# A change to a kernel

A Trainium2 kernel in raw Bass. Each change is traced through the code before it is run; then its result is given, and at the end why.

## The inputs

From the reference program:

~~~python
kernel_name = 'mk_decoder_postln_d1_seqx_r4_4b5d56'
~~~

The reference program's inputs, by name, type and shape:

~~~text
x: float32 [4, 1024, 256]
ctx_1024: float32 [4, 154, 256]
L0_attn_W_attn: float32 [256, 768]
L0_attn_b_attn: float32 [768]
L0_attn_W_proj: float32 [256, 256]
L0_attn_b_proj: float32 [256]
L0_attn_omega: float32 [16, 128]
L0_xattn_W_attn: float32 [256, 768]
L0_xattn_b_attn: float32 [768]
L0_xattn_W_proj: float32 [256, 256]
L0_xattn_b_proj: float32 [256]
L0_ffn_router_weight: float32 [16, 256]
L0_ffn_e_bias: float32 [16]
L0_ffn_gate_w: float32 [16, 128, 256]
L0_ffn_up_w: float32 [16, 128, 256]
L0_ffn_down_w: float32 [16, 256, 128]
L0_ffn_sh_gate_w: float32 [256, 256]
L0_ffn_sh_up_w: float32 [256, 256]
L0_ffn_sh_down_w: float32 [256, 256]
~~~

## The kernel

This version passes the check below. Parts that the changes do not touch are left out, as marked.

~~~python
from contextlib import ExitStack
import concourse.bass as bass
from concourse import mybir
F32 = mybir.dt.float32
BF16 = mybir.dt.bfloat16
F32R = mybir.dt.float32r
ALU = mybir.AluOpType
ACT = mybir.ActivationFunctionType
AX = mybir.AxisListType
B, T, C = 4, 1024, 256
HEADS, HD = 16, 16
FEAT = 128
MEM = 154
EXPERTS, SHARED, INNER = 16, 2, 128
# ... lines 15 to 17 left out
DEN_EPS = 1e-6
P = 128
TILE = 512
HALVES = T // TILE
CT = C // P
TB = TILE // P
QUADS = HEADS // 4
NQ = B * QUADS
BLOCKS = T // P
V1 = HD + 1
VW = 4 * V1
PARTS = 3
LEFT = ((0, 3, 0, 1), (3, 2, 1, 1), (5, 1, 2, 1))
RIGHT = ((0, 3, 0, 3), (3, 2, 0, 2), (5, 1, 0, 1))
SIX = 6
STACK = SIX * HD
STACK1 = STACK + PARTS
START = 1
BIG = 3.0e38
# ... lines 37 to 44 stand in the diff
    def __exit__(self, *a):
        self.ctx.__exit__(*a)
# ... lines 47 to 54 stand in the diff
        self.held.append(self.nc.alloc_semaphore(f"{self.name}_{name}"))
        return self.held[-1]
    def chain_sem(self):
        self.held.append(self.nc.alloc_semaphore(f"{self.name}_chain"))
        self.chain = self.held[-1]
        return self.chain
    def start(self, eng):
        for sem in self.held:
            if sem is not self.chain:
                eng.sem_inc(sem, START)
    def sems(self, name, n):
        return [self.sem(f"{name}{i}") for i in range(n)]
    def block(self):
        return self.ctx.enter_context(self.nc.Block())
class Chain:
    def __init__(self, eng, sem):
        self.eng, self.sem, self.n = eng, sem, 0
    def restart(self):
        self.eng.sem_clear(self.sem)
        self.n = 0
    def link(self, ins):
        self.n += 1
        ins.then_inc(self.sem, 1)
        self.eng.wait_ge(self.sem, self.n)
QUAD_ROWS = 4 * HD
def load_stack(eng, dst, parts, quad, order, sem):
    for first, count, part, n in order:
        src = parts[part:part + n, bass.ds(quad * QUAD_ROWS, QUAD_ROWS)].rearrange("r (d h) t -> r d (h t)", d=HD)
# ... lines 83 to 93 stand in the diff
    n_tiles = B * C // P
    with Phase(nc, "pj") as ph:
        om = ph.sb("om", [HD, FEAT])
# ... lines 97 to 104 left out
        bias = ph.sb("bias", [P, 6])
        bias_v = ph.sb("bias_v", [P, C])
# ... lines 107 to 114 left out
        consts_in, chain_sem = ph.sem("consts_in"), ph.chain_sem()
# ... lines 116 to 124 left out
        qk_out = ph.sems("qk_out", HALVES * NS)
        v_out_sem = ph.sems("v_out", 2)
# ... lines 127 to 133 left out
        n_out = ph.sems("n_out", 2)
        n_consts = 4
        blk = ph.block()
        def load_x(eng, b, half):
            eng.dma_start(x[:, half], xT[bass.ds(b * C, C), half * TILE:(half + 1) * TILE]
                          .rearrange("(a p) t -> p a t", p=P)).then_inc(x_in[half], 16)
# ... lines 140 to 145 stand in the diff
            sp.dma_start(select[:, :, :], io["select"]).then_inc(consts_in, 16)
            def batch_row(b):
                for half in range(HALVES):
                    cols = slice(half * TILE, (half + 1) * TILE)
                    for s in range(NS):
                        sp.wait_ge(qk_split[s % 2], b * (HALVES * NS // 2) + half * (NS // 2) + s // 2 + 1 + START)
                        sp.dma_start(out[s // CT][:, bass.ds(b * C + (s % CT) * P, P), cols].rearrange("r c t -> c r t"), parts[:, half * NS + s]).then_inc(qk_out[half * NS + s], 16)
                    sp.wait_ge(v_full, b * HALVES + half + 1 + START)
                    for t in range(TB):
                        rows = v_out.rearrange("(i t) w -> i t w", t=T)[bass.ds(b * QUADS, QUADS),
                                                                        half * TILE + t * P:half * TILE + (t + 1) * P]
                        sp.dma_start(rows.rearrange("g t w -> t g w"),
                                     v[:, half, t].rearrange("p (g h) d -> p g (h d)", g=QUADS)).then_inc(v_out_sem[half], 16)
                    sp.wait_ge(n_split, b * HALVES + half + 1 + START)
                    sp.dma_start(io["norms"][:, bass.ds(b * 2 * HEADS, 2 * HEADS), cols].rearrange("n h t -> h n t"),
                                 n_parts[:, half]).then_inc(n_out[half], 16)
            for half in range(HALVES):
# ... lines 163 to 170 stand in the diff
            for half in range(HALVES):
                sp.wait_ge(v_out_sem[half], 16 * TB * B + START)
                sp.wait_ge(n_out[half], 16 * B + START)
        @blk.tensor
        def _(pe):
            pe.wait_ge(w_split, 1 + START)
            with pe.Fori(0, B) as b:
                for half in range(HALVES):
                    n = b * HALVES + half
                    pe.wait_ge(x_split, n + 1 + START)
                    for s in range(NS):
                        pe.wait_ge(qk_full[s % 2], b * (HALVES * NS // 2) + half * (NS // 2) + s // 2 + START)
                        cols = slice(s * P, (s + 1) * P)
# ... lines 184 to 253 left out
        def _(dve):
# ... lines 255 to 267 left out
            with dve.Fori(0, B) as b:
                chain.restart()
                for half in range(HALVES):
# ... lines 271 to 280 left out
                    for t in range(TB):
                        last = nc.vector.tensor_tensor(v[:, half, t, :, 0:HD],
# ... lines 283 to 286 left out
                    dve.wait_ge(n_out[half], b * 16 + START)
                    chain.link(nc.vector.tensor_copy(n_parts[:, half, 0], ps_n[:, :]))
                    chain.link(nc.vector.tensor_tensor(n_rest[:, :], ps_n[:, :], n_parts[:, half, 0], ALU.subtract))
# ... lines 290 to 305 stand in the diff
        att = ph.sb("att", [P, 2, 4, P])
        stateT = ph.sb("stateT", [P, FEAT])
        state = ph.sb("state", [P, P])
        y = ph.sb("y", [P, SLOTS, T])
        ps_kT, ps_qT, ps_k, ps_att = (ph.ps(n, [P, 4, P]) for n in ("ps_kT", "ps_qT", "ps_k", "ps_att"))
        ps_y = ph.ps("ps_y", [P, TILE])
# ... lines 312 to 325 stand in the diff
        def state_step(kk, pr, c):
            return kk * (SLOTS * (BLOCKS - 1)) + pr * (BLOCKS - 1) + c
        blk = ph.block()
        @blk.sync
        def _(sp):
            ph.start(sp)
            for first, count, part, n in RIGHT:
                src = io["omega_parts"][part:part + n]
# ... lines 334 to 359 stand in the diff
            pe.wait_ge(cleared, 3 + START)
            def features(kk, pr, c):
                if c == 0:
                    pe.wait_ge(landed[pr], kk * (16 * LOADS) + 16 * LOADS + START)
                cols = slice(c * P, (c + 1) * P)
# ... lines 365 to 429 left out
            def quad(kk, pr, following):
                for c in range(BLOCKS - 1):
                    exps(kk, pr, c + 1)
                    if c < BLOCKS - 2:
                        exp_k(kk, pr, c + 1)
                if following is not None:
                    exps(*following, 0)
                    exp_k(*following, 0)
# ... lines 438 to 445 left out
        def _(dve):
            nc.vector.memset(omega[STACK:STACK1, :], 1.0).then_inc(cleared, 1)
# ... lines 448 to 457 stand in the diff
                            dve.wait_ge(stateT_ps, state_step(kk, pr, c) + 1 + START)
                            nc.vector.tensor_copy(stateT[:, :], ps_stateT[:, 0:FEAT]).then_inc(stateT_done, 1)
# ... lines 460 to 464 left out
def layernorm_stats(nc, dve, chain, z, stats, moments, var):
    for t in range(TB):
        ins = nc.vector.bn_stats(stats[:, t], z[:, t])
    chain.link(ins)
    for t in range(TB):
# ... lines 470 to 476 stand in the diff
    AHEAD = 1 if on else 2
# ... lines 478 to 491 stand in the diff
        xT = ph.sb("xT", [P, HALVES, CT, TILE])
        stats, moments = ph.sb("stats", [P, TB, 6]), ph.sb("moments", [P, TB, 2])
# ... lines 494 to 511 stand in the diff
            v = ph.sb("v", [P, 2, TB, HEADS, V1])
            ps_qk = ph.ps("ps_qk", [P, 2, TILE])
            ps_v = ph.ps("ps_v", [P, TB, C])
            qk_ps, v_ps, qk_first = ph.sem("qk_ps"), ph.sem("v_ps"), ph.sem("qk_first")
            qk_full = ph.sems("qk_full", 2)
            qk_split = ph.sems("qk_split", 2)
# ... lines 518 to 524 stand in the diff
            ps_s = ph.ps("ps_s", [P, TB, P])
# ... lines 526 to 533 stand in the diff
        def wait_summed(eng, n, behind):
            if not (isinstance(n, int) and n < behind):
# ... lines 536 to 583 stand in the diff
                        load_inputs(sp, b, half)
                    sp.wait_ge(normed[half], b + 1 + START)
                    sp.dma_start(xo_d[bass.ds(b * T + half * TILE, TILE)].rearrange("(n p) c -> p n c", p=P),
                                 xn[:, half]).then_inc(stored[half], 16)
                    cols = slice(half * TILE, (half + 1) * TILE)
# ... lines 589 to 593 left out
                    for s in range(NS):
                        sp.wait_ge(qk_split[s % 2], use(b, half, s) + 1 + START)
                        sp.dma_start(out[s // CT][:, bass.ds(b * C + (s % CT) * P, P), cols].rearrange("r c t -> c r t"), parts[:, s]).then_inc(qk_out[s], 16)
                    sp.wait_ge(v_full, tile(b, half) + 1 + START)
                    for t in range(TB):
                        rows = io["v"].rearrange("(i t) w -> i t w", t=T)[bass.ds(b * QUADS, QUADS),
# ... lines 600 to 608 stand in the diff
                    sp.wait_ge(v_out[half], 16 * TB * B + START)
                else:
                    sp.wait_ge(stored_T[half], 16 * B + START)
                    sp.wait_ge(scores_out[half], 16 * B + START)
            if on:
                for s in range(NS):
                    sp.wait_ge(qk_out[s], 16 * B * HALVES + START)
        @blk.gpsimd
        def _(pool):
            nc.gpsimd.memset(power[:, :], -0.5).then_inc(power_set, 1)
            pool.wait_ge(power_set, 1 + START)
            if not on:
                for e in range(W_SLOTS):
# ... lines 622 to 632 stand in the diff
            def root(b, half):
                pool.wait_ge(var_ready, tile(b, half) + 1 + START)
# ... lines 635 to 713 left out
        def _(act):
# ... lines 715 to 729 left out
            def row(b, first, more):
                for half in range(HALVES):
# ... lines 732 to 743 left out
                    if on:
                        for s in range(NS):
                            act.wait_ge(qk_ps, n * NS + s + 1 + START)
                            act.wait_ge(qk_out[s], n * 16 + START)
                            nc.scalar.activation(parts[:, s, 0], ps_qk[:, s % 2], ACT.Identity,
                                                 bias=bias_qk[:, s:s + 1]).then_inc(qk_first, 1)
                            act.wait_ge(qk_split[s % 2], n * (NS // 2) + START)
                            nc.scalar.activation(full[:, s], ps_qk[:, s % 2], ACT.Identity,
                                                 bias=bias_qk[:, s:s + 1]).then_inc(qk_full[s % 2], 1)
# ... lines 753 to 759 left out
        def _(dve):
            chain = Chain(dve, chain_sem)
            if on:
# ... lines 763 to 772 stand in the diff
            nc.vector.reciprocal(den[:, :], den[:, :]).then_inc(den_inv, 1)
            dve.wait_ge(consts_in, 16 * N_CONST + START)
# ... lines 775 to 803 left out
            def copy_v(b, half):
                dve.wait_ge(v_ps, tile(b, half) + 1 + START)
                dve.wait_ge(v_out[half], b * (16 * TB) + START)
                for t in range(TB):
                    last = nc.vector.tensor_tensor(v[:, half, t, :, 0:HD],
# ... lines 809 to 832 left out
    for half in range(HALVES):
# ... lines 834 to 844 left out
MAX_PIECES = [(j, t, n, n * BANK, min(MEM + (t + 1) * P, (n + 1) * BANK))
              for t in range(BLOCKS) for j in range(4) for n in range(-(-(MEM + (t + 1) * P) // BANK))]
PIECES = len(MAX_PIECES)
# ... lines 848 to 860 left out
def pieces_between(lead):
    steps = []
    for half, kind, kb, first, units in GROUPS_OF_QUAD:
# ... lines 864 to 872 left out
    through[-1] = PIECES
    return through
LAG = 2
# ... lines 876 to 893 stand in the diff
        neg_max = ph.sb("neg_max", [P, 4 * BLOCKS])
        max_rest = ph.sb("max_rest", [4 * BLOCKS, P])
        max_parts = ph.sb("max_parts", [4 * BLOCKS, 2, PARTS, P], BF16)
        ps_s = ph.ps("ps_s", [P, 2, 2, TILE])
        ps_m = ph.ps("ps_m", [P, MAX_BANKS, BANK])
# ... lines 899 to 905 stand in the diff
        turn = ph.sem("turn")
# ... lines 907 to 913 stand in the diff
        def after(b, g, n=1):
            nb, ng = b + (g + n) // QUADS, (g + n) % QUADS
# ... lines 916 to 918 left out
        def _(sp):
# ... lines 920 to 932 stand in the diff
                    sp.dma_start(q[g][STACK + part:STACK + part + 1].rearrange("a h t -> a (h t)"),
                                 max_parts[:, g % 2, part]).then_inc(max_in[g], 16)
            def batch_row(b, last):
                for g in range(QUADS):
                    if not (last and g == QUADS - 1):
                        maxima(*after(b, g))
                    if last:
                        for e in range(g * W_SLOTS // QUADS, (g + 1) * W_SLOTS // QUADS):
                            weights.load(sp, io, e)
# ... lines 942 to 957 stand in the diff
            pe.wait_ge(cleared, 2 + START)
            def piece(b, g, m):
                j, t, _, lo, hi = MAX_PIECES[m]
# ... lines 961 to 1017 left out
            def batch_row(b):
# ... lines 1019 to 1046 left out
                while waiting:
                    next_sums(QUADS - 1, step - 1)
            through = pieces_between(LEAD)
            for m in range(PIECES + LEAD):
# ... lines 1051 to 1056 stand in the diff
        @blk.scalar
        def _(act):
            def copy_half(b, g, half):
                act.wait_ge(summed, quad_before(b, g) * HALVES + half + 1 + START)
                act.wait_ge(stored[g % 2], b * (QUADS // 2 * 16) + g // 2 * 16 + START)
                nc.scalar.activation(y[:, g % 2, half * TILE:(half + 1) * TILE], ps_y[:, :], ACT.Copy).then_inc(y_done, 1)
            with act.Fori(0, B) as b:
                for g in range(QUADS):
                    for half, kind, kb, first, units in GROUPS_OF_QUAD:
                        for u in units:
                            s, slot = u % 2, prob_slot(g, u)
                            act.wait_ge(scored, quad_before(b, g) * UNITS + u + 1 + START)
                            if kind == "rest":
                                src, dst = ps_s[:, s, 0], prob[:, slot, 0]
# ... lines 1071 to 1091 left out
        def _(dve):
            chain = Chain(dve, chain_sem)
            chain.link(nc.vector.memset(piece_max[:, :, :, :], -BIG))
            nc.vector.memset(ps_y[:, :], 0.0)
            for i in range(SLOTS):
                chain.link(nc.vector.memset(km[i][STACK:STACK1, :, :], 0.0))
                nc.vector.memset(km[i][STACK:STACK1, :, 0:MEM], 1.0)
                nc.vector.memset(k[i][STACK:STACK1, :, :], 1.0).then_inc(cleared, 1)
                if i == 0:
                    dve.wait_ge(consts_in, 32 + START)
# ... lines 1102 to 1107 stand in the diff
                    dve.wait_ge(piece_ps, quad_before(b, g) * PIECES + m + 1 + START)
# ... lines 1109 to 1115 stand in the diff
                                        AX.X, ALU.max, negate=True).then_inc(max_done, 1)
                if after(b, g) is not None:
                    dve.wait_ge(max_done, quad_before(b, g) + 1 + START)
                    reduce_pieces(*after(b, g), 0, FIRST_PIECES)
                dve.wait_ge(max_ps, quad_before(b, g) + 1 + START)
                if g < 2:
                    dve.wait_ge(max_in[g + 2], b * (16 * PARTS) + START)
                else:
                    dve.wait_ge(max_in[g - 2], b * (16 * PARTS) + 16 * PARTS + START)
                to = max_parts[:, g % 2]
                chain.link(nc.vector.tensor_copy(to[:, 0], turned))
                chain.link(nc.vector.tensor_tensor(max_rest[:, :], turned, to[:, 0], ALU.subtract))
# ... lines 1128 to 1140 stand in the diff
ALLB = NT * TB
STEPS = NT * ALL_EXPERTS
SUMS = EXPERTS + 1
FIRST_BLOCKS = TB
W_SLOTS = 6
class Weights:
    def __init__(self, nc, ph):
        self.nc = nc
        self.raw = ph.sb("raw", [P, W_SLOTS, EXPERT_W])
        self.w_in = ph.sems("w_in", ALL_EXPERTS)
        self.hi_done, self.split = ph.sem("hi_done"), ph.sem("split")
    def add_parts(self, ph):
        self.hi, self.lo = ph.sb("hi", [P, ALL_EXPERTS, EXPERT_W], F32R), ph.sb("lo", [P, ALL_EXPERTS, EXPERT_W], F32R)
    def load(self, eng, io, e):
        if e >= 2 * W_SLOTS:
            eng.wait_ge(self.split, e - W_SLOTS + 1)
        eng.dma_start(self.raw[:, e % W_SLOTS], io["experts"][:, e]).then_inc(self.w_in[e], 16)
    def round_up(self, act, e):
        act.wait_ge(self.w_in[e], 16)
        self.nc.scalar.activation(self.hi[:, e], self.raw[:, e % W_SLOTS], ACT.Copy).then_inc(self.hi_done, 1)
    def remainder(self, pool, e):
        pool.wait_ge(self.hi_done, e + 1)
        self.nc.gpsimd.tensor_tensor(self.lo[:, e], self.raw[:, e % W_SLOTS], self.hi[:, e].bitcast(F32), ALU.subtract).then_inc(self.split, 1)
def experts(nc, io, weights):
# ... lines 1165 to 1167 left out
    with Phase(nc, "mo") as ph:
# ... lines 1169 to 1186 left out
        consts_in, chain_sem, power_set = ph.sem("consts_in"), ph.chain_sem(), ph.sem("power_set")
# ... lines 1188 to 1191 left out
        var_ready, rooted, normed, stored = (ph.sem(n) for n in ("var_ready", "rooted", "normed", "stored"))
# ... lines 1193 to 1204 left out
            def load_x(n):
                sp.dma_start(x[:, n % 2], io["x3"][tile_rows(n)].rearrange("(n p) c -> p n c", p=P)).then_inc(x_in[n], 16)
# ... lines 1207 to 1308 left out
        def _(dve):
# ... lines 1310 to 1395 left out
            def add_up(n, i):
# ... lines 1397 to 1404 left out
                else:
                    dve.wait_ge(added, n * SUMS + i)
                    for t in range(TB):
                        last = nc.vector.scalar_tensor_tensor(acc[:, t], ps_o[:, s, t], keep[:, n * TB + t, i - 1:i],
                                                              acc[:, t], ALU.mult, ALU.add)
                last.then_inc(added, 1)
            def close(n, following):
                dve.wait_ge(added, (n + 1) * SUMS)
                layernorm_stats(nc, dve, chain, acc, stats, moments, var).then_inc(var_ready, 1)
                if following:
                    multiply(following + 2)
                dve.wait_ge(rooted, n + 1)
                for t in range(TB):
                    last = ts(x[:, n % 2, t], acc[:, t], moments[:, t, 0:1], rstd[:, t:t + 1], ALU.subtract, ALU.mult)
                last.then_inc(normed, 1)
                if following:
                    rest(following + 2)
# ... lines 1422 to 1456 left out
SCRATCH = {
# ... lines 1458 to 1460 left out
    "score": ((B * T, EXPERTS), F32), "combine": ((B * T, EXPERTS), F32), "x2": ((B * T, C), F32), "x3": ((B * T, C), F32), "xT2": ((B * C, T), F32), "xT3": ((B * C, T), F32),
}
def decoder_layer(nc, io):
# ... lines 1464 to 1479 stand in the diff
            L0_ffn_sh_down_w):
    import numpy as np
    def rows(v, n):
# ... lines 1483 to 1487 left out
    ctx = np.asarray(ctx_1024)
# ... lines 1489 to 1492 left out
    heads = ctx.reshape(B, MEM, QUADS, 4, HD).transpose(0, 2, 1, 3, 4).reshape(NQ, MEM, 4, HD)
    mem = np.zeros((NQ, P, VW + P), np.float32)
    first = mem[:, :, 0:VW].reshape(NQ, P, 4, V1)
# ... lines 1496 to 1502 left out
    for n, (w, b, wo, bo) in enumerate(((L0_attn_W_attn, L0_attn_b_attn, L0_attn_W_proj, L0_attn_b_proj),
                                        (L0_xattn_W_attn, L0_xattn_b_attn, L0_xattn_W_proj, L0_xattn_b_proj)), 1):
# ... lines 1505 to 1537 left out
    io = {n: nc.dram_tensor(n, a.shape, mybir.dt.from_np(a.dtype), kind="ExternalInput").ap() for n, a in arrays.items()}
# ... lines 1539 to 1542 left out
~~~

## The check

Each version is built for the chip and then run in the instruction-level simulator with its race detector on. The run must end, and the outputs must be finite and agree with the reference within bounds. A version can fail by a data race, a semaphore race, a deadlock, NaN or inf, wrong values, a read of memory that it has not written, or a refusal by the build. The simulator fills memory that was never written with NaN and refuses most reads of bytes that still belong to an earlier tile. The race detector takes semaphore waits and drains, with what follows from them, as order. Queue order serves between TensorE's matmuls and transposes, except in the row-tile case below; on another engine it does not order a compute instruction's write after an earlier compute instruction's read, whatever the distance. It also counts as data races, when nothing orders them, two engines on one PSUM bank and 32-partition quadrant, reads included; two matmuls from different row tiles of one tiling mode into one bank and quadrant; and two Pool instructions in which different Q7 cores both read or both write the same 16 partitions, the cores being counted from each operand's start partition. A wait on an engine's compute instruction covers its earlier compute instructions. Most reads of SBUF or PSUM bytes last written under another tensor's name are refused, padding included.

## Change 1, to the kernel above

~~~diff
--- before.py
+++ after.py
@@ -37,8 +37,8 @@
 MEMR = MEM - P
 MEMW = P + 32
 class Phase:
-    def __init__(self, nc, name):
-        self.nc, self.name, self.ctx, self.held = nc, name, ExitStack(), []
+    def __init__(self, nc, name, side=None):
+        self.nc, self.name, self.ctx, self.held, self.side = nc, name, ExitStack(), [], side
         self.chain = None
     def __enter__(self):
         return self
@@ -47,8 +47,10 @@
         if a[0] is None:
             self.nc.clear_and_free_semaphores(self.held)
             self.nc.all_engine_barrier()
+    def close(self):
+        self.ctx.close()
     def sb(self, name, shape, dt=F32):
-        return self.ctx.enter_context(self.nc.sbuf_tensor(f"{self.name}_{name}", shape, dt))
+        return self.ctx.enter_context(self.nc.sbuf_tensor(f"{self.name}_{name}", shape, dt, side=self.side))
     def ps(self, name, shape, dt=F32):
         return self.ctx.enter_context(self.nc.psum_tensor(f"{self.name}_{name}", shape, dt))
     def sem(self, name):
@@ -83,11 +85,92 @@
         if n < count:
             src = src.broadcast_to([count, *src.shape[1:]])
         eng.dma_start(dst[first * HD:(first + count) * HD].rearrange("p h t -> p (h t)"), src).then_inc(sem, 16)
+class LinearInputs:
+    LOADS = 9
+    EARLY = 2
+    def __init__(self, whole):
+        self.landed = whole.sems("linear_landed", QUADS)
+    def place(self, ph):
+        self.q = [ph.sb(f"q{i}", [STACK1, 4, T], BF16) for i in range(QUADS)]
+        self.k = [ph.sb(f"k{i}", [STACK1, 4, T], BF16) for i in range(QUADS)]
+        self.v = [ph.sb(f"v{i}", [P, BLOCKS, VW]) for i in range(QUADS)]
+    def load(self, eng, io, b, g):
+        heads = bass.ds(b * HEADS + g * 4, 4)
+        for side, (dst, stored_parts) in enumerate(((self.q[g], io["q_parts"]), (self.k[g], io["k_parts"]))):
+            load_stack(eng, dst, stored_parts, b * QUADS + g, LEFT, self.landed[g])
+            eng.dma_start(dst[STACK:STACK1], io["norms"].rearrange("n (h s) t -> n h s t", s=2)[:, heads, side]).then_inc(self.landed[g], 16)
+        eng.dma_start(self.v[g][:, :, :], io["v"][bass.ds(b * (QUADS * T) + g * T, T)]
+                      .rearrange("(n p) w -> p n w", p=P)).then_inc(self.landed[g], 16)
+class SoftmaxInputs:
+    LOADS = 11
+    EARLY = 2
+    def __init__(self, whole):
+        self.landed = whole.sems("softmax_landed", QUADS)
+    def place(self, ph):
+        self.q = [ph.sb(f"q{i}", [STACK1, 4, T], BF16) for i in range(QUADS)]
+        self.k = [ph.sb(f"k{i}", [STACK1, 4, T], BF16) for i in range(QUADS)]
+        self.km = [ph.sb(f"km{i}", [STACK1, 4, MEMW], BF16) for i in range(QUADS)]
+        self.v = [ph.sb(f"v{i}", [P, BLOCKS, VW]) for i in range(QUADS)]
+        self.vm = [ph.sb(f"vm{i}", [P, VW + P]) for i in range(QUADS)]
+    def load(self, eng, io, b, g):
+        quad, landed = b * QUADS + g, self.landed[g]
+        load_stack(eng, self.q[g], io["q_parts"], quad, LEFT, landed)
+        load_stack(eng, self.k[g], io["k_parts"], quad, RIGHT, landed)
+        load_stack(eng, self.km[g], io["mem_parts"], quad, RIGHT, landed)
+        eng.dma_start(self.v[g][:, :, :], io["v"][bass.ds(b * (QUADS * T) + g * T, T)]
+                      .rearrange("(n p) w -> p n w", p=P)).then_inc(landed, 16)
+        eng.dma_start(self.vm[g][:, :], io["mem"][bass.ds(b * (QUADS * P) + g * P, P)]).then_inc(landed, 16)
+class CloseInputs:
+    LOADS = 5
+    def __init__(self, whole, stage):
+        self.stage = stage
+        self.consts_in = whole.sem(f"close{stage}_consts_in")
+        self.landed = whole.sems(f"close{stage}_landed", HALVES)
+        self.n_const = 6 if stage == 1 else 4
+    def place(self, ph):
+        self.w = ph.sb("w", [P, CT, C])
+        self.bias = ph.sb("bias", [P, TB, C])
+        self.ident = ph.sb("ident", [P, P])
+        self.y = ph.sb("y", [P, HALVES, CT, TILE])
+        self.inv = ph.sb("inv", [P, HALVES, CT, TILE])
+        self.x = ph.sb("x", [P, HALVES, TB, C])
+        if self.stage == 1:
+            self.w_qkv = ph.sb("w_qkv", [P, CT, 3 * C])
+            self.bias_qk = ph.sb("bias_qk", [P, 6])
+            self.bias_v = ph.sb("bias_v", [P, C])
+        else:
+            self.router = ph.sb("router", [P, CT, 32])
+    def load_consts(self, eng, io):
+        stage = self.stage
+        eng.dma_start(self.w[:, :, :], io[f"wo{stage}"].rearrange("(a p) n -> p a n", p=P)).then_inc(self.consts_in, 16)
+        eng.dma_start(self.bias[:, :, :], io[f"bo{stage}"]).then_inc(self.consts_in, 16)
+        eng.dma_start(self.ident[:, :], io["ident"]).then_inc(self.consts_in, 16)
+        if stage == 1:
+            eng.dma_start(self.w_qkv[:, :, :], io["w2"].rearrange("(a p) n -> p a n", p=P)).then_inc(self.consts_in, 16)
+            eng.dma_start(self.bias_qk[:, :], io["bT2"]).then_inc(self.consts_in, 16)
+            eng.dma_start(self.bias_v[:, :], io["bv2"]).then_inc(self.consts_in, 16)
+        else:
+            eng.dma_start(self.router[:, :, :], io["router"].rearrange("(a p) e -> p a e", p=P)).then_inc(self.consts_in, 16)
+    def load(self, eng, io, b, half):
+        cols = slice(half * TILE, (half + 1) * TILE)
+        for a in range(CT):
+            heads = bass.ds(b * HEADS + a * (HEADS // CT), HEADS // CT)
+            rows = io["y"].rearrange("(h r) t -> h r t", r=32)[heads, 0:HD, cols]
+            eng.dma_start(self.y[:, half, a], rows).then_inc(self.landed[half], 16)
+        for a in range(CT):
+            heads = io["inv"][bass.ds(b * HEADS + a * (HEADS // CT), HEADS // CT), cols]
+            eng.dma_start(self.inv[:, half, a], heads.unsqueeze(1).broadcast_to([HEADS // CT, HD, TILE])).then_inc(self.landed[half], 16)
+        eng.dma_start(self.x[:, half], io[f"x{self.stage}"][bass.ds(b * T + half * TILE, TILE)]
+                      .rearrange("(n p) c -> p n c", p=P)).then_inc(self.landed[half], 16)
+def den_rows(io, b):
+    return io["y"].rearrange("(h r) (s t) -> h r s t", r=32, t=P)[bass.ds(b * HEADS, HEADS), HD]
+def inv_rows(io, b):
+    return io["inv"].rearrange("h (s t) -> (h s) t", t=P)[bass.ds(b * P, P)]
 def three_passes(nc, out, left, right, start, stop):
     nc.tensor.matmul(out, left[0], right[1], start=start, stop=False)
     nc.tensor.matmul(out, left[1], right[0], start=False, stop=False)
     return nc.tensor.matmul(out, left[0], right[0], start=False, stop=stop)
-def project(nc, io):
+def project(nc, io, whole, linear):
     xT, w_d, bT_d, bv_d, v_out = io["xT1"], io["w1"], io["bT1"], io["bv1"], io["v"]
     out = (io["q_parts"], io["k_parts"])
     NS = 2 * CT
@@ -140,6 +223,7 @@
         @blk.sync
         def _(sp):
             ph.start(sp)
+            whole.start(sp)
             sp.dma_start(w[:, :, :], w_d.rearrange("(a p) n -> p a n", p=P)).then_inc(consts_in, 16)
             sp.dma_start(bias[:, :], bT_d).then_inc(consts_in, 16)
             sp.dma_start(bias_v[:, :], bv_d).then_inc(consts_in, 16)
@@ -163,8 +247,15 @@
                 load_x(sp, 0, half)
             sp.dma_start(om[:, :], io["omega"]).then_inc(keys_in, 16)
             sp.dma_start(mk[:, :, :], io["memT"].rearrange("(a p) s -> p a s", p=P)).then_inc(keys_in, 16)
-            with sp.Fori(0, B) as b:
+            for b in range(B):
                 batch_row(b)
+                if 1 <= b <= linear.EARLY:
+                    for sem in qk_out:
+                        sp.wait_ge(sem, 16 + START)
+                    for half in range(HALVES):
+                        sp.wait_ge(v_out_sem[half], 16 * TB + START)
+                        sp.wait_ge(n_out[half], 16 + START)
+                    linear.load(sp, io, 0, b - 1)
             sp.wait_ge(keys_out, 16 * (1 + PARTS) + START)
             for sem in qk_out:
                 sp.wait_ge(sem, 16 * B + START)
@@ -290,16 +381,15 @@
                     chain.link(nc.vector.tensor_copy(n_parts[:, half, 1], n_rest[:, :]))
                     nc.vector.tensor_tensor(n_parts[:, half, 2], n_rest[:, :], n_parts[:, half, 1],
                                             ALU.subtract).then_inc(n_split, 1)
-def linear_attention(nc, io):
+def linear_attention(nc, io, linear, closing):
     SLOTS = QUADS
     ROUNDS = NQ // SLOTS
     with Phase(nc, "la") as ph:
         omega = ph.sb("omega", [STACK1, FEAT], BF16)
         cap = ph.sb("cap", [P, 4, P])
         ident = ph.sb("ident", [P, P])
-        q = [ph.sb(f"q{i}", [STACK1, 4, T], BF16) for i in range(SLOTS)]
-        k = [ph.sb(f"k{i}", [STACK1, 4, T], BF16) for i in range(SLOTS)]
-        v = [ph.sb(f"v{i}", [P, BLOCKS, VW]) for i in range(SLOTS)]
+        q, k, v, landed = linear.q, linear.k, linear.v, linear.landed
+        den = ph.sb("den", [P, P])
         phi_kT = ph.sb("phi_kT", [P, 2, 4, P])
         phi_qT = ph.sb("phi_qT", [P, 2, 4, P])
         phi_k = ph.sb("phi_k", [P, 2, 4, FEAT])
@@ -312,14 +402,14 @@
         ps_stateT = ph.ps("ps_stateT", [P, TILE])
         ps_state = ph.ps("ps_state", [P, TILE])
         consts_in, cleared = ph.sem("consts_in"), ph.sem("cleared")
-        landed = ph.sems("landed", SLOTS)
+        den_in, den_inv, inv_out, chain_sem = ph.sem("den_in"), ph.sem("den_inv"), ph.sem("inv_out"), ph.chain_sem()
         kT_ps, qT_ps, k_ps, att_ps, y_ps, stateT_ps, state_ps = (
             ph.sem(n) for n in ("kT_ps", "qT_ps", "k_ps", "att_ps", "y_ps", "stateT_ps", "state_ps"))
         kT_done, qT_done, k_done, att_done, stateT_done, state_done = (
             ph.sem(n) for n in ("kT_done", "qT_done", "k_done", "att_done", "stateT_done", "state_done"))
         y_done = ph.sems("y_done", SLOTS)
         stored = ph.sems("stored", SLOTS)
-        LOADS = 9
+        LOADS = linear.LOADS
         N_CONST = 5
         def step(kk, pr, c):
             return kk * (SLOTS * BLOCKS) + pr * BLOCKS + c
@@ -334,26 +424,31 @@
                 sp.dma_start(omega[first * HD:(first + count) * HD, :], src).then_inc(consts_in, 16)
             sp.dma_start(cap[:, :, :], io["cap"]).then_inc(consts_in, 16)
             sp.dma_start(ident[:, :], io["ident"]).then_inc(consts_in, 16)
-            def load(kk, pr):
-                heads = bass.ds(kk * HEADS + pr * 4, 4)
-                for side, (dst, stored_parts) in enumerate(((q[pr], io["q_parts"]), (k[pr], io["k_parts"]))):
-                    load_stack(sp, dst, stored_parts, kk * SLOTS + pr, LEFT, landed[pr])
-                    sp.dma_start(dst[STACK:STACK1], io["norms"].rearrange("n (h s) t -> n h s t", s=2)[:, heads, side]).then_inc(landed[pr], 16)
-                sp.dma_start(v[pr][:, :, :], io["v"][bass.ds(kk * (SLOTS * T) + pr * T, T)]
-                             .rearrange("(n p) w -> p n w", p=P)).then_inc(landed[pr], 16)
             def around(kk, more):
                 for pr in range(SLOTS):
                     sp.wait_ge(y_done[pr], kk * BLOCKS + BLOCKS + START)
                     sp.dma_start(io["y"][bass.ds(kk * (SLOTS * P) + pr * P, P)], y[:, pr]).then_inc(stored[pr], 16)
                     if more:
-                        load(kk + 1, pr)
-            for pr in range(SLOTS):
-                load(0, pr)
+                        linear.load(sp, io, kk + 1, pr)
+                    elif pr == 0:
+                        sp.wait_ge(inv_out, 16 + START)
+                        closing.load_consts(sp, io)
+                        for half in range(HALVES):
+                            closing.load(sp, io, 0, half)
+                if more:
+                    for pr in range(SLOTS):
+                        sp.wait_ge(stored[pr], kk * 16 + 16 + START)
+                    sp.dma_start(den[:, :], den_rows(io, kk)).then_inc(den_in, 16)
+                    sp.wait_ge(den_inv, kk + 1 + START)
+                    sp.dma_start(inv_rows(io, kk), den[:, :]).then_inc(inv_out, 16)
+            for pr in range(linear.EARLY, SLOTS):
+                linear.load(sp, io, 0, pr)
             with sp.Fori(0, ROUNDS - 1) as kk:
                 around(kk, True)
             around(ROUNDS - 1, False)
             for pr in range(SLOTS):
                 sp.wait_ge(stored[pr], ROUNDS * 16 + START)
+            sp.wait_ge(inv_out, (ROUNDS - 1) * 16 + START)
         @blk.tensor
         def _(pe):
             pe.wait_ge(consts_in, 16 * N_CONST + START)
@@ -448,10 +543,17 @@
             nc.vector.memset(ps_y[:, :], 0.0).then_inc(cleared, 1)
             nc.vector.memset(ps_stateT[:, :], 0.0).then_inc(cleared, 1)
             dve.wait_ge(consts_in, 16 * N_CONST + START)
-            with dve.Fori(0, ROUNDS) as kk:
+            chain = Chain(dve, chain_sem)
+            for kk in range(ROUNDS):
                 for pr in range(SLOTS):
                     dve.wait_ge(stored[pr], kk * 16 + START)
                     for c in range(BLOCKS):
+                        if kk and pr == 0 and c == BLOCKS // 2:
+                            dve.wait_ge(den_in, kk * 16 + START)
+                            chain.link(nc.vector.tensor_scalar(den[:, :], den[:, :], DEN_EPS * FEAT, None, ALU.add))
+                            if kk > 1:
+                                dve.wait_ge(inv_out, (kk - 1) * 16 + START)
+                            nc.vector.reciprocal(den[:, :], den[:, :]).then_inc(den_inv, 1)
                         dve.wait_ge(att_ps, step(kk, pr, c) + 1 + START)
                         nc.vector.tensor_tensor(att[:, c % 2], ps_att[:, :, :], cap[:, :, :], ALU.min).then_inc(att_done, 1)
                         if c < BLOCKS - 1:
@@ -470,7 +572,7 @@
         ins = nc.vector.bn_aggr(moments[:, t], stats[:, t])
     chain.link(ins)
     return nc.vector.tensor_scalar(var[:, :], moments[:, :, 1], LN_EPS, None, ALU.add)
-def close_attention(nc, io, stage, weights=None):
+def close_attention(nc, io, stage, closing, softmax=None, weights=None):
     x_d, xo_d = io[f"x{stage}"], io[f"x{stage + 1}"]
     eps = DEN_EPS * FEAT if stage == 1 else 0.0
     on = stage == 1
@@ -478,14 +580,10 @@
     out = (io["q_parts"], io["k_parts"])
     NS = 2 * CT
     with Phase(nc, f"cl{stage}") as ph:
-        w = ph.sb("w", [P, CT, C])
-        bias = ph.sb("bias", [P, TB, C])
-        ident = ph.sb("ident", [P, P])
-        den = ph.sb("den", [P, T * B * HEADS // P])
-        y = ph.sb("y", [P, HALVES, CT, TILE])
-        inv = ph.sb("inv", [P, HALVES, CT, TILE])
+        w, bias, ident, y, inv, x = closing.w, closing.bias, closing.ident, closing.y, closing.inv, closing.x
+        consts_in, landed = closing.consts_in, closing.landed
+        den = ph.sb("den", [P, P])
         yn = ph.sb("yn", [P, HALVES, CT, TILE])
-        x = ph.sb("x", [P, HALVES, TB, C])
         xb = ph.sb("xb", [P, HALVES, TB, C])
         z = ph.sb("z", [P, TB, C])
         xn = ph.sb("xn", [P, HALVES, TB, C])
@@ -494,18 +592,15 @@
         var, power, rstd = (ph.sb(n, [P, TB]) for n in ("var", "power", "rstd"))
         ps_o = ph.ps("ps_o", [P, AHEAD, TB, C])
         ps_t = ph.ps("ps_t", [P, CT, TILE])
-        consts_in, chain_sem, power_set = ph.sem("consts_in"), ph.chain_sem(), ph.sem("power_set")
-        den_in, den_inv, inv_out, first_in, first_inv = (ph.sem(n) for n in ("den_in", "den_inv", "inv_out", "first_in", "first_inv"))
-        landed = ph.sems("landed", HALVES)
+        chain_sem, power_set = ph.chain_sem(), ph.sem("power_set")
+        den_in, den_inv, inv_out = (ph.sem(n) for n in ("den_in", "den_inv", "inv_out"))
         scaled, biased, o_ps, summed, var_ready, rooted = (
             ph.sem(n) for n in ("scaled", "biased", "o_ps", "summed", "var_ready", "rooted"))
         turn = ph.sem("turn")
         normed, stored, stored_T = (ph.sems(n, HALVES) for n in ("normed", "stored", "stored_T"))
         t_ps, t_done = ph.sem("t_ps"), ph.sem("t_done")
         if on:
-            w_qkv = ph.sb("w_qkv", [P, CT, 3 * C])
-            bias_qk = ph.sb("bias_qk", [P, 6])
-            bias_v = ph.sb("bias_v", [P, C])
+            w_qkv, bias_qk, bias_v = closing.w_qkv, closing.bias_qk, closing.bias_v
             full = ph.sb("full", [P, NS, TILE])
             rest = ph.sb("rest", [P, NS, TILE])
             parts = ph.sb("parts", [P, NS, PARTS, TILE], BF16)
@@ -518,7 +613,7 @@
             v_full = ph.sem("v_full")
             qk_out, v_out = ph.sems("qk_out", NS), ph.sems("v_out", 2)
         else:
-            router = ph.sb("router", [P, CT, 32])
+            router = closing.router
             scoreT = ph.sb("scoreT", [P, TILE])
             score = ph.sb("score", [P, HALVES, TB, EXPERTS])
             ps_r = ph.ps("ps_r", [32, TILE])
@@ -526,8 +621,8 @@
             cleared = ph.sem("cleared")
             r_ps, r_done, s_ps, s_done = (ph.sem(n) for n in ("r_ps", "r_done", "s_ps", "s_done"))
             scores_out = ph.sems("scores_out", HALVES)
-        N_CONST = 6 if on else 4
-        LOADS = 5
+        N_CONST = closing.n_const
+        LOADS = closing.LOADS
         blk = ph.block()
         def tile(b, half):
             return b * HALVES + half
@@ -536,48 +631,16 @@
                 eng.wait_ge(summed, n - behind + 1 + START)
         def use(b, half, s):
             return b * (HALVES * NS // 2) + half * (NS // 2) + s // 2
-        def load_y(eng, b, half):
-            for a in range(CT):
-                rows = io["y"].rearrange("(h r) t -> h r t", r=32)[bass.ds(b * HEADS + a * (HEADS // CT), HEADS // CT), 0:HD,
-                                                                 half * TILE:(half + 1) * TILE]
-                eng.dma_start(y[:, half, a], rows).then_inc(landed[half], 16)
-        def load_inv(eng, b, half):
-            for a in range(CT):
-                heads = io["inv"][bass.ds(b * HEADS + a * (HEADS // CT), HEADS // CT), half * TILE:(half + 1) * TILE]
-                eng.dma_start(inv[:, half, a], heads.unsqueeze(1).broadcast_to([HEADS // CT, HD, TILE])).then_inc(landed[half], 16)
-        def load_x(eng, b, half):
-            eng.dma_start(x[:, half], x_d[bass.ds(b * T + half * TILE, TILE)]
-                          .rearrange("(n p) c -> p n c", p=P)).then_inc(landed[half], 16)
         def load_inputs(eng, b, half):
             eng.wait_ge(biased, tile(b, half) + 1 + START)
-            load_y(eng, b + 1, half)
-            load_inv(eng, b + 1, half)
-            load_x(eng, b + 1, half)
+            closing.load(eng, io, b + 1, half)
         @blk.sync
         def _(sp):
             ph.start(sp)
-            rows = io["y"].rearrange("(h r) t -> h r t", r=32)
-            for a in range(CT):
-                heads = rows[a * (HEADS // CT):(a + 1) * (HEADS // CT), HD, 0:TILE]
-                sp.dma_start(inv[:, 0, a], heads.unsqueeze(1).broadcast_to([HEADS // CT, HD, TILE])).then_inc(first_in, 16)
-            sp.dma_start(den[:, :], io["y"].rearrange("(h r) (s t) -> h r s t", r=32, s=2)[:, HD]).then_inc(den_in, 16)
-            load_y(sp, 0, 0)
-            load_x(sp, 0, 0)
-            sp.dma_start(w[:, :, :], io[f"wo{stage}"].rearrange("(a p) n -> p a n", p=P)).then_inc(consts_in, 16)
-            sp.dma_start(bias[:, :, :], io[f"bo{stage}"]).then_inc(consts_in, 16)
-            sp.dma_start(ident[:, :], io["ident"]).then_inc(consts_in, 16)
-            if on:
-                sp.dma_start(w_qkv[:, :, :], io["w2"].rearrange("(a p) n -> p a n", p=P)).then_inc(consts_in, 16)
-                sp.dma_start(bias_qk[:, :], io["bT2"]).then_inc(consts_in, 16)
-                sp.dma_start(bias_v[:, :], io["bv2"]).then_inc(consts_in, 16)
-            else:
-                sp.dma_start(router[:, :, :], io["router"].rearrange("(a p) e -> p a e", p=P)).then_inc(consts_in, 16)
-            load_y(sp, 0, 1)
-            load_x(sp, 0, 1)
+            sp.dma_start(den[:, :], den_rows(io, B - 1)).then_inc(den_in, 16)
             sp.wait_ge(den_inv, 1 + START)
-            sp.dma_start(io["inv"].rearrange("h (s t) -> (h s) t", s=2), den[:, :]).then_inc(inv_out, 16)
+            sp.dma_start(inv_rows(io, B - 1), den[:, :]).then_inc(inv_out, 16)
             sp.wait_ge(inv_out, 16 + START)
-            load_inv(sp, 0, 1)
             def batch_row(b, more):
                 for half in range(HALVES):
                     if not on and more:
@@ -600,9 +663,14 @@
                                                                           half * TILE + t * P:half * TILE + (t + 1) * P]
                         sp.dma_start(rows.rearrange("g t w -> t g w"),
                                      v[:, half, t].rearrange("p (g h) d -> p g (h d)", g=QUADS)).then_inc(v_out[half], 16)
-            with sp.Fori(0, B - 1) as b:
-                batch_row(b, True)
-            batch_row(B - 1, False)
+            for b in range(B):
+                batch_row(b, b + 1 < B)
+                if on and 1 <= b <= softmax.EARLY:
+                    for s in range(NS):
+                        sp.wait_ge(qk_out[s], 16 * HALVES + START)
+                    for half in range(HALVES):
+                        sp.wait_ge(v_out[half], 16 * TB + START)
+                    softmax.load(sp, io, 0, b - 1)
             for half in range(HALVES):
                 sp.wait_ge(stored[half], 16 * B + START)
                 if on:
@@ -622,11 +690,7 @@
                     weights.remainder(pool, e)
             pool.wait_ge(consts_in, 16 * N_CONST + START)
             def inputs(b, half):
-                if half == 0:
-                    pool.wait_ge(landed[0], b * (16 * LOADS) + 16 * (LOADS - CT) + START)
-                    pool.wait_ge(first_inv, 1 + START)
-                else:
-                    pool.wait_ge(landed[1], b * (16 * LOADS) + 16 * LOADS + START)
+                pool.wait_ge(landed[half], b * (16 * LOADS) + 16 * LOADS + START)
                 wait_summed(pool, tile(b, half), 2)
                 nc.gpsimd.tensor_tensor(yn[:, half], y[:, half], inv[:, half], ALU.mult).then_inc(scaled, 1)
                 nc.gpsimd.tensor_tensor(xb[:, half], x[:, half], bias[:, :, :], ALU.add).then_inc(biased, 1)
@@ -763,10 +827,6 @@
                 chain.link(nc.vector.memset(v[:, :, :, :, HD:V1], 1.0))
             else:
                 nc.vector.memset(scoreT[:, :], 0.0).then_inc(cleared, 1)
-            dve.wait_ge(first_in, 16 * CT + START)
-            if eps:
-                chain.link(nc.vector.tensor_scalar(inv[:, 0], inv[:, 0], eps, None, ALU.add))
-            nc.vector.reciprocal(inv[:, 0], inv[:, 0]).then_inc(first_inv, 1)
             dve.wait_ge(den_in, 16 + START)
             if eps:
                 chain.link(nc.vector.tensor_scalar(den[:, :], den[:, :], eps, None, ALU.add))
@@ -876,18 +936,15 @@
 PROB_SLOTS = 2 * (LAG + 1)
 def prob_slot(g, u):
     return (g * UNITS + u) % PROB_SLOTS
-def softmax_attention(nc, io, weights):
+def softmax_attention(nc, io, softmax, closing, weights):
     SLOTS = QUADS
     with Phase(nc, "sa") as ph:
         ident = ph.sb("ident", [P, P])
         eye = ph.sb("eye", [P, P], BF16)
         later_f = ph.sb("later_f", [P, P])
         later = ph.sb("later", [P, P], BF16)
-        q = [ph.sb(f"q{i}", [STACK1, 4, T], BF16) for i in range(SLOTS)]
-        k = [ph.sb(f"k{i}", [STACK1, 4, T], BF16) for i in range(SLOTS)]
-        km = [ph.sb(f"km{i}", [STACK1, 4, MEMW], BF16) for i in range(SLOTS)]
-        v = [ph.sb(f"v{i}", [P, BLOCKS, VW]) for i in range(SLOTS)]
-        vm = [ph.sb(f"vm{i}", [P, VW + P]) for i in range(SLOTS)]
+        q, k, km, v, vm, landed = softmax.q, softmax.k, softmax.km, softmax.v, softmax.vm, softmax.landed
+        den = ph.sb("den", [P, P])
         prob = ph.sb("prob", [P, PROB_SLOTS, 2, TILE])
         y = ph.sb("y", [P, 2, T])
         piece_max = ph.sb("piece_max", [P, 4, BLOCKS, PIECE_SLOTS])
@@ -899,7 +956,8 @@
         ps_y = ph.ps("ps_y", [P, TILE])
         turned = ps_m[0:4 * BLOCKS, TURN_BANK, 0:P]
         consts_in, cleared, chain_sem = ph.sem("consts_in"), ph.sem("cleared"), ph.chain_sem()
-        landed, max_in, stored = ph.sems("landed", SLOTS), ph.sems("max_in", SLOTS), ph.sems("stored", 2)
+        max_in, stored = ph.sems("max_in", SLOTS), ph.sems("stored", 2)
+        den_in, den_inv, inv_out = ph.sem("den_in"), ph.sem("den_inv"), ph.sem("inv_out")
         scored = ph.sem("scored")
         expd = ph.sems("expd", 2)
         masked, summed = ph.sem("masked"), ph.sem("summed")
@@ -907,7 +965,7 @@
         y_done = ph.sem("y_done")
         piece_ps, piece_done = ph.sem("piece_ps"), ph.sems("piece_done", MAX_BANKS)
         max_done, max_ps, max_split = ph.sem("max_done"), ph.sem("max_ps"), ph.sem("max_split")
-        LOADS = 11
+        LOADS = softmax.LOADS
         LEAD = 14
         def quad_before(b, g):
             return b * QUADS + g
@@ -920,13 +978,6 @@
             ph.start(sp)
             for dst, name in ((ident, "ident"), (later_f, "later")):
                 sp.dma_start(dst[:, :], io[name]).then_inc(consts_in, 16)
-            def load(b, g):
-                load_stack(sp, q[g], io["q_parts"], quad_before(b, g), LEFT, landed[g])
-                load_stack(sp, k[g], io["k_parts"], quad_before(b, g), RIGHT, landed[g])
-                load_stack(sp, km[g], io["mem_parts"], quad_before(b, g), RIGHT, landed[g])
-                sp.dma_start(v[g][:, :, :], io["v"][bass.ds(b * (QUADS * T) + g * T, T)]
-                             .rearrange("(n p) w -> p n w", p=P)).then_inc(landed[g], 16)
-                sp.dma_start(vm[g][:, :], io["mem"][bass.ds(b * (QUADS * P) + g * P, P)]).then_inc(landed[g], 16)
             def maxima(b, g):
                 sp.wait_ge(max_split, quad_before(b, g) + 1 + START)
                 for part in range(PARTS):
@@ -942,16 +993,28 @@
                     sp.wait_ge(y_done, (quad_before(b, g) + 1) * HALVES + START)
                     sp.dma_start(io["y"][bass.ds(b * (QUADS * P) + g * P, P)], y[:, g % 2]).then_inc(stored[g % 2], 16)
                     if not last:
-                        load(b + 1, g)
-            for g in range(QUADS):
-                sp.wait_ge(cleared, g + 1 + (g > 0) + START)
-                load(0, g)
+                        softmax.load(sp, io, b + 1, g)
+                    elif g == 1:
+                        sp.wait_ge(inv_out, 16 + START)
+                        closing.load_consts(sp, io)
+                        for half in range(HALVES):
+                            closing.load(sp, io, 0, half)
+                if not last:
+                    for pr in range(2):
+                        sp.wait_ge(stored[pr], b * (QUADS // 2 * 16) + QUADS // 2 * 16 + START)
+                    sp.dma_start(den[:, :], den_rows(io, b)).then_inc(den_in, 16)
+                    sp.wait_ge(den_inv, b + 1 + START)
+                    sp.dma_start(inv_rows(io, b), den[:, :]).then_inc(inv_out, 16)
+            for g in range(softmax.EARLY, QUADS):
+                sp.wait_ge(cleared, g + 2 + START)
+                softmax.load(sp, io, 0, g)
             maxima(0, 0)
             with sp.Fori(0, B - 1) as b:
                 batch_row(b, False)
             batch_row(B - 1, True)
             for pr in range(2):
                 sp.wait_ge(stored[pr], NQ // 2 * 16 + START)
+            sp.wait_ge(inv_out, 16 * (B - 1) + START)
         @blk.tensor
         def _(pe):
             pe.wait_ge(consts_in, 32 + START)
@@ -1051,6 +1114,7 @@
                 if m == PIECES + START_PIECES:
                     turn_maxima(0, 0)
                 piece(0, m // PIECES, m % PIECES)
+            pe.wait_ge(cleared, SLOTS + 1 + START)
             with pe.Fori(0, B - 1) as b:
                 batch_row(b)
             batch_row(B - 1)
@@ -1102,6 +1166,7 @@
                     nc.vector.tensor_copy(eye[:, :], ident[:, :])
                     nc.vector.tensor_copy(later[:, :], later_f[:, :]).then_inc(cleared, 1)
             FIRST_PIECES = START_PIECES + 1
+            DEN_AT = 40
             def reduce_pieces(b, g, first, end):
                 for m in range(first, end):
                     j, t, n, lo, hi = MAX_PIECES[m]
@@ -1109,7 +1174,13 @@
                     s = PIECE_BANK[m][0]
                     nc.vector.tensor_reduce(piece_max[:, j, t, n:n + 1], ps_m[:, s, 0:hi - lo], AX.X, ALU.max).then_inc(piece_done[s], 1)
             def quad(b, g):
-                reduce_pieces(b, g, FIRST_PIECES, PIECES)
+                if b and g == 1:
+                    reduce_pieces(b, g, FIRST_PIECES, DEN_AT)
+                    dve.wait_ge(den_in, b * 16 + START)
+                    if b > 1:
+                        dve.wait_ge(inv_out, (b - 1) * 16 + START)
+                    nc.vector.reciprocal(den[:, :], den[:, :]).then_inc(den_inv, 1)
+                reduce_pieces(b, g, DEN_AT if b and g == 1 else FIRST_PIECES, PIECES)
                 for s in range(MAX_BANKS):
                     dve.wait_ge(piece_done[s], (quad_before(b, g) + 1) * BANK_USES[s] + START)
                 nc.vector.tensor_reduce(neg_max[:, :], piece_max[:, :, :, :].rearrange("p h t n -> p (h t) n"),
@@ -1128,13 +1199,10 @@
                 chain.link(nc.vector.tensor_copy(to[:, 1], max_rest[:, :]))
                 nc.vector.tensor_tensor(to[:, 2], max_rest[:, :], to[:, 1], ALU.subtract).then_inc(max_split, 1)
             reduce_pieces(0, 0, 0, FIRST_PIECES)
-            with dve.Fori(0, B - 1) as b:
+            for b in range(B):
                 chain.restart()
                 for g in range(QUADS):
                     quad(b, g)
-            chain.restart()
-            for g in range(QUADS):
-                quad(B - 1, g)
 EXPERT_W = 2 * C + C
 UP, DOWN = C, 2 * C
 NT = B * HALVES
@@ -1464,16 +1532,31 @@
     for name, (shape, dt) in SCRATCH.items():
         if name not in io:
             io[name] = nc.dram_tensor(f"s_{name}", shape, dt).ap()
-    project(nc, io)
-    linear_attention(nc, io)
-    close_attention(nc, io, 1)
-    with Phase(nc, "mw") as ph:
-        weights = Weights(nc, ph)
-        softmax_attention(nc, io, weights)
-        with Phase(nc, "mh") as ph_parts:
-            weights.add_parts(ph_parts)
-            close_attention(nc, io, 2, weights)
-            experts(nc, io, weights)
+    with Phase(nc, "all") as whole:
+        linear, softmax = LinearInputs(whole), SoftmaxInputs(whole)
+        first, second = CloseInputs(whole, 1), CloseInputs(whole, 2)
+        linear_tiles = Phase(nc, "li")
+        linear.place(linear_tiles)
+        project(nc, io, whole, linear)
+        first_tiles = Phase(nc, "c1", "right")
+        first.place(first_tiles)
+        linear_attention(nc, io, linear, first)
+        linear_tiles.close()
+        softmax_tiles = Phase(nc, "si")
+        softmax.place(softmax_tiles)
+        close_attention(nc, io, 1, first, softmax=softmax)
+        first_tiles.close()
+        with Phase(nc, "mw", "right") as ph:
+            weights = Weights(nc, ph)
+            second_tiles = Phase(nc, "c2", "right")
+            second.place(second_tiles)
+            softmax_attention(nc, io, softmax, second, weights)
+            softmax_tiles.close()
+            with Phase(nc, "mh") as ph_parts:
+                weights.add_parts(ph_parts)
+                close_attention(nc, io, 2, second, weights=weights)
+                second_tiles.close()
+                experts(nc, io, weights)
 def lay_out(x, ctx_1024, L0_attn_W_attn, L0_attn_b_attn, L0_attn_W_proj, L0_attn_b_proj, L0_attn_omega,
             L0_xattn_W_attn, L0_xattn_b_attn, L0_xattn_W_proj, L0_xattn_b_proj, L0_ffn_router_weight,
             L0_ffn_e_bias, L0_ffn_gate_w, L0_ffn_up_w, L0_ffn_down_w, L0_ffn_sh_gate_w, L0_ffn_sh_up_w,
~~~

### Trace

1. The hunks, in order.
- `Phase`: a `side` argument for SBUF tensors, and `close()`.
- `LinearInputs`, `SoftmaxInputs`, `CloseInputs`: input tiles and `landed`/`consts_in` semaphores moved out of the phases. `den_rows` and `inv_rows` address one batch row.
- `project`: `whole.start(sp)`, SP loop unrolled, early loads of quads 0 and 1 behind `qk_out`, `v_out_sem`, `n_out`.
- `linear_attention`: new `den` [P, P], `den_in`, `den_inv`, `inv_out`, a chain. SP loads `den`, stores `inv` and preloads the closing inputs. The DVE loop is unrolled, with an add and a reciprocal.
- `close_attention`: `den` for batch 3 only, `first_in`/`first_inv` removed, early softmax loads, one Pool wait on `landed`.
- `softmax_attention`: the same `den` scheme, a new PE wait on `cleared`, `DEN_AT = 40`, DVE loop unrolled.
- `decoder_layer`: tile lifetimes on two sides.

2. Space per partition, against about 208 KiB.
- `li`: 8 × 8 KiB + 4 × 2176 B = 72.5 KiB. `si`: adds `km` 5 KiB and `vm` 3 KiB, about 80.6 KiB.
- `c1`: 2 + 4 + 0.5 + 24 + 6 + 1 = 37.5 KiB. `c2`: about 31 KiB.
- Close 1: 80.6 + 37.5 + 36 (`yn`, `xb`, `z`, `xn`, `xT`) + 28 (`full`, `rest`, `parts`) + 8.5 (`v`) + 0.5 ≈ 191 KiB.
- Softmax: 80.6 + 18 + 31 + 24 + 8 + about 4 ≈ 166 KiB.
- Close 2: with 18 experts, 108 + 18 + 31 + 36 + 3 ≈ 196 KiB.
- The `project` tiles are left out, so that total cannot be formed.
Frees are last-in-first-out on each side: left `li`, `si`, `mh` in turn; right `c1`, then `mw` under `c2`. The sums that can be formed fit.

3. `whole.start(sp)` adds START to all `landed` and closing `consts_in` semaphores before SP issues any DMA. Their waits come in later phases, behind `all_engine_barrier()`. `landed[0]` reaches 16 × 9 + 1 = 145 from the early load, which is PE's wait at kk = 0. Closing `landed[half]` gets 2 + 2 + 1 = 5 DMAs, so 81 at b = 0, matching the new Pool wait; the removed `first_inv` wait goes with the removed DVE block.

4. Early loads. After `batch_row(1)` SP waits for 17 on each `qk_out`, 65 on `v_out_sem`, 17 on `n_out`, while batch 1's stores may be in flight. Can those fill the count?
- `n_out`: batch 1's store follows `n_split`, which follows `dve.wait_ge(n_out[half], b * 16 + START)` = 17. Closed.
- The matching waits for `qk_out` and `v_out_sem` in `project` are left out.
- Close 1: SP waits for 33 on `qk_out[s]`. The third store follows `qk_split`; ACT's work for tile n = 2 sits behind `act.wait_ge(qk_out[s], n * 16 + START)` = 33, and the DVE split lines are left out. `copy_v` waits for 65 on `v_out[half]` at b = 1, before `v_full`, so that count is batch 0's alone.

5. Shapes. `io["y"]` has 16 × 128 = 2048 rows = 64 heads × 32. `den_rows` gives [16, 8, 128], row 16 of each head, 128 × 128 elements for `den`. `inv_rows` takes rows b × 128 onward of `(h s) t`, the same order. The DVE operands are fp32 SBUF, and `chain.link` orders the add before the reciprocal.

6. Linear `den` cycle, SP order, by hand.
- kk = 0: four y stores, waits `stored[pr]` ≥ 17, load L0 into `den`, wait `den_inv` ≥ 2, store S0 from `den` (`inv_out` → 17).
- kk = 1: per slot a wait `y_done[pr]` ≥ 17, y store, loads; waits `stored[pr]` ≥ 33; load L1 into `den`.
- kk = 2: the same with L2 after S1.
- kk = 3: no `den` load.
DVE acts at round kk + 1, pr 0, c = 4, which needs `landed[0]` of that round, issued before SP blocks on `den_inv`. The cycle makes progress.

7. Is L1's write of `den` ordered after S0's read of `den`? Only `inv_out` ≥ 17 marks the end of S0. Its waits:
- `dve.wait_ge(inv_out, (kk - 1) * 16 + START)` under `if kk > 1`, first at kk = 2. It stands after `dve.wait_ge(den_in, kk * 16 + START)` = 33, that is after L1 has landed.
- `sp.wait_ge(inv_out, 16 + START)` in the last round, after L1 and L2.
- The final wait for 49.
Between S0 and L1, SP waits only on `y_done` and `stored`. `y_done` of round 1 descends from DVE round 1, which skips the `inv_out` wait. `stored` counts later DMAs of the same queue. The Trainium skill, "DMA: Bandwidth & Descriptors", states that HWDGE completion is not first-in-first-out per issuing engine and that the completion semaphore is the ordering a kernel author has; its guarantee about an earlier read holds only within one queue of one DMA engine. The check takes semaphore waits and drains as order, and no wait on S0's semaphore precedes L1. The write L1 and the read S0 are unordered, and L2 against S1 likewise, since DVE waits for 33 only at kk = 3.

8. `inv_out` as a semaphore. S1 follows `den_inv` ≥ 3, which follows the DVE wait for 17; S2 follows the wait for 33. SP's late wait for 17 is therefore met by S0 alone. On `den_in`, L1 follows SP's wait `den_inv` ≥ 2, which follows DVE's wait for 17. These counts are unambiguous.

9. Closing preload in the last linear round. Batch 0 of `y` is covered by `stored` ≥ 17, batch 0 of `inv` by the wait for 17. Batches 1 and 2 are covered by the final wait for 49 and the barrier. Batch 3 is stored in the closing phase and waited for before `batch_row`. Every `inv` row has its writer before its reader.

10. Softmax `cleared`. The counts run 2 (`k[0]`), 3 (`later`), 4, 5, 6. Early loads write rows 0:96 and the memsets rows 96:99, disjoint partitions. SP waits for 5 and 6 at g = 2, 3; PE waits for 6 before `batch_row`. The bodies of the prologue pieces are left out.

11. Softmax `den`. SP blocks on `den_inv` at the end of batch b. DVE reaches the reciprocal at (b + 1, g = 1), piece 40. The maxima of (b + 1, 0) and all loads of b + 1 were issued before the block; the PE lines are left out. The `inv_out` wait again follows the `den_in` wait, and SP reloads `den` at b = 1 with no wait on the store of b = 0. Step 7's fault repeats here, later in the run.

12. Weighing. The printed counts, shapes and space sums close. The missing order between the store from `den` and the next load into it holds on every schedule. It is first met at L1 in linear round 1, again at L2, then twice in the softmax phase. A whole round separates the two DMAs, so the values would probably be right, but the detector goes by waits. The forecast is a data race on `la_den`.

Verdict before the run: it fails with a data race (chance of passing: 17 in 100).

### Result

The version failed with a semaphore race.

~~~text
SemaphoreRace: PE (I-5323) waits for semaphore $119 cl1_scaled >= 2, which can be met by SP (I-5070) (incremented it to 1), Pool (I-5271) (incremented it to 2) and also by Pool (I-5271) (incremented it to 2), Pool (I-5274) (incremented it to 3): on hardware the wait may pass after either.
~~~

## Trying a fix

PE's wait for `cl1_scaled` >= 2 should count SP's START and Pool's first product. The message says Pool's I-5271 and I-5274 could meet it alone. `ph.start(sp)` stands in close 1, but change 1 moved `landed` and `consts_in` into `whole` and their DMAs into the linear phase, so neither Pool wait implies that start any more. `power_set` >= 2 covers only the START on `power_set`, which `held` puts before the one on `scaled`. Pool's two `inputs` calls may therefore run first. A repair must put all of `ph.start(sp)` before Pool's first `scaled` and `biased`. `den_in` >= 17 does: its DMA follows the start, and nothing else increments it. PE's and ACT's chains likely descend from `scaled`; DVE already waits for `den_in`. The line serves close 2 too; the linear and softmax phases keep their own `consts_in`.

~~~diff
--- before.py
+++ after.py
@@ -689,4 +689,5 @@
                 for e in range(W_SLOTS):
                     weights.remainder(pool, e)
+            pool.wait_ge(den_in, 16 + START)
             pool.wait_ge(consts_in, 16 * N_CONST + START)
             def inputs(b, half):
~~~

`den_in` reaches 17 only with its START and the whole first DMA, so every START of the phase precedes Pool's I-5271, and I-5274 comes after it. The DMA depends on nothing from Pool, so no deadlock arises, and no space is added. The risks are a left-out PE or ACT increment that does not descend from `scaled`, and the reuse of `den` in the softmax phase in step 11, which the first message may have hidden. A pass is somewhat more likely than not. Chance of passing: 62 in 100.

The patched version passed the check.

The run confirms that the `den_in` wait clears the message; the patched version was not run on a chip. It cures with more order than needed: Pool's first `scaled` and `biased` now also wait for the whole batch 3 `den` load, an overlap given up. "before Pool's first `scaled` and `biased`" asked too much: for the wait in the message it is enough that START precedes I-5274, the increment that the wait does not count. For `landed`, "their DMAs into the linear phase" holds only for close 1's batch 0; later `landed` loads stay in close 1. That PE and ACT descend from `scaled` was a guess at left-out lines.

## Why change 1 failed

The rule comes from the message: a wait is refused when an increment that it did not count may stand in for one that it did. The uncounted increment is safe when it is ordered after the wait, or after the increments that the wait counted. Here I-5274 was ordered after neither the wait nor SP's START. Before the change, Pool's waits on loads that SP issued after `ph.start(sp)` gave that order. Both sets contain Pool's first increment, so by count the data is ready either way, and at this wait only the checker objects.

The patched version keeps the `den` lines blamed by the trace. SP's wait on `stored[pr]` likely orders them: the 128-partition y stores follow the `inv` store on SP's 16 rings, and the Trainium skill, "DMA: Bandwidth & Descriptors", states that a later descriptor's completion implies an earlier one in that queue has finished reading.

The trace in hindsight. Step 3 closed on a count: "so 81 at b = 0, matching the new Pool wait". The number is right, but the step did not ask what else that wait had ordered, and no step visited `scaled`. The diff shows what was needed: `consts_in, landed = closing.consts_in, closing.landed`, and the loads removed from SP's block.

Step 7 concluded "The write L1 and the read S0 are unordered", and step 12 repeated it as holding "on every schedule". No run supports this: the patched version has the same lines and passed. Step 7 set aside the guarantee that "holds only within one queue of one DMA engine" without counting engines. The round 1 y stores, awaited at 33, span 128 partitions and so likely cover every ring that S0 used. Step 11 carried the same error into the softmax phase. The counts in steps 2, 8 and 10 recount correctly.

To carry over. When a phase's input loads move into an earlier phase, check each engine whose first waits were on those loads: list what the waits also ordered, here the START increments of the phase's semaphores. Then see that each increment which a wait does not count still follows that wait, or follows START and the other increments that the wait counts.
